# A change to a kernel

A Trainium2 kernel in raw Bass. Each change is traced through the code before it is run; then its result is given, and at the end why.

## The inputs

The reference program's inputs, by name, type and shape:

~~~text
x: float32 [16, 128, 256]
ctx_2048: float32 [16, 128, 256]
mask_BxSxS2_ff0: float32 [16, 128, 128]
g_xattn: float32 [4]
g_ffn: float32 [4]
L0_xattn_Wq: float32 [512, 256]
L0_xattn_Wk: float32 [256, 64]
L0_xattn_Wv: float32 [256, 64]
L0_xattn_Wsk: float32 [256, 64]
L0_xattn_Wsv: float32 [256, 64]
L0_xattn_Wo: float32 [256, 256]
L0_ffn_router_w: float32 [8, 256]
L0_ffn_w1: float32 [8, 256, 128]
L0_ffn_w2: float32 [8, 256, 128]
L0_ffn_w3: float32 [8, 128, 256]
L1_xattn_gamma: float32 []
L1_ffn_gate_w: float32 [8, 256]
L1_ffn_expert_w: float32 [8, 256, 256]
L1_ffn_expert_b: float32 [8, 256]
L2_xattn_wq: float32 [256, 256]
L2_xattn_bq: float32 [256]
L2_xattn_wk: float32 [256, 256]
L2_xattn_bk: float32 [256]
L2_xattn_wv: float32 [256, 256]
L2_xattn_bv: float32 [256]
L2_xattn_wo: float32 [256, 256]
L2_xattn_bo: float32 [256]
L2_ffn_factors: float32 [8, 256, 256]
L2_ffn_bias: float32 [256]
L3_ffn_w12: float32 [8, 256, 256]
L3_ffn_w3: float32 [8, 256, 128]
L3_ffn_router_w: float32 [8, 256]
L3_ffn_expert_bias: float32 [8]
L3_ffn_sw1: float32 [1024, 256]
L3_ffn_sw2: float32 [1024, 256]
L3_ffn_sw3: float32 [256, 1024]
~~~

## The kernel

This version passes the check below. Parts that the changes do not touch are left out, as marked.

~~~python
import numpy as np
from contextlib import ExitStack
import concourse.bass as bass
from concourse import mybir
F32 = mybir.dt.float32
BF16 = mybir.dt.bfloat16
F32R = mybir.dt.float32r
U32 = mybir.dt.uint32
I32 = mybir.dt.int32
ALU = mybir.AluOpType
ACT = mybir.ActivationFunctionType
AX = mybir.AxisListType
NB = 16
T = 128
C = 256
NC = C // 128
# ... lines 17 to 40 left out
    def __init__(self, sem, per, credit=0, base=0):
        self.sem, self.per, self.credit = sem, per, base + credit
        self.given = credit
    def at(self, item, k):
        return item * self.per + (k + self.credit)
def bass_program(nc, a, out, n_stages=8):
    ctx = ExitStack()
    with ctx:
# ... lines 49 to 55 left out
        def bank(n, k=1):
            return psum[:, 512 * n:512 * (n + k)]
# ... lines 58 to 72 left out
        xn = sb("xn", [128, 2, 2, C])
# ... lines 74 to 89 left out
        PT = sb("PT", [128, 12 * 512])
# ... lines 91 to 93 left out
        ctxT = sb("ctxT", [128, 2, NC, T])
# ... lines 95 to 175 left out
        qpad = sb("qpad", [128, 16, 32])
# ... lines 177 to 191 left out
        def over(at, name, shape, dt=F32):
            return nc.alloc_sbuf_tensor_at(name, shape, dt, offset=at)
        W7 = 12288
        w7h = over(arena_at, "w7h", [128, W7], F32R)
        w7l = over(early, "w7l", [128, W7], F32R)
# ... lines 197 to 206 left out
        W7C = W7 // NB
        w7_raw01 = over(parts_at, "w7_raw", [128, 2, W7C])
        w7_raw2 = over(ebias_at, "w7_raw2", [128, W7C])
        cnat_more = over(cparts_at, "cnat_more", [128, 2, C])
        ctx_rows = [cnat[:, 0], cnat[:, 1], cnat_more[:, 0], cnat_more[:, 1]]
        w7_raw = [w7_raw01[:, 0], w7_raw01[:, 1], w7_raw2[:], PT[:, 4096:4096 + W7C]]
# ... lines 213 to 296 left out
        def stage_flags(s, names, n_items=NB):
            for n, per, credit in names:
                count = NB // 2 if n[-1] in "01" else NB if (n, per, credit) in LN else n_items
                if (n, credit) not in shared:
                    shared[n, credit] = [sem(n + (f"_{credit}" if credit else "")), 0]
                entry = shared[n, credit]
                f[s, n] = Flag(entry[0], per, credit, entry[1])
                entry[1] += per * count
        given = set()
        def give(eng, keys):
            for key in keys:
                fl = f.get(key)
                if fl and fl.given and (key[1], fl.given) not in given:
                    given.add((key[1], fl.given))
                    eng.sem_inc(fl.sem, fl.given)
        LN = [("stats", 1, 0), ("mv", 1, 0), ("veps", 1, 0), ("rstd", 1, 0), ("xn", 1, 0)]
        stage_flags(0, [
            ("ctx_loaded0", 16, 0), ("ctx_loaded1", 16, 0),
            ("stats", 1, 0), ("mv", 1, 0), ("veps", 1, 0), ("rstd", 1, 0), ("xn", 1, 0), ("xnT_psum", 1, 0), ("xnT", 1, 0),
            ("qkv_psum", 1, 0), ("qkv", 2, 0), ("qparts", 4, 0), ("kparts", 4, 0), ("placed", len(VALUE_ROWS), 0),
            ("kT_psum", 1, 0), ("qT_psum", 2, 0), ("qkT", 3, 0),
            ("sq", 5, 0), ("mx", 5, 0), ("mparts", 4, 0), ("mxT_psum", 1, 0), ("mxT", 1, 0),
            ("st", 4, 0), ("p", 4, 0), ("pv", 1, 0), ("pvc", 1, 0), ("pvT", 1, 0), ("rden", 1, 0), ("on", 1, 0), ("oT_psum", 1, 0), ("oT", 1, 0), ("y", 1, 0)])
        UP_RING, DISTANCE = 4, 3
        def ff_flags(s):
            names = LN + [("xnT_psum", 1, 0), ("xnT", 1, 0), ("y", {3: 4, 5: 1, 7: 8}[s], 4 if s == 7 else 0),
                          ("acc", {3: 17, 5: 1, 7: 1}[s], {3: 8, 5: 2, 7: 2}[s])]
            if s == 5:
                names += [("bias", 4, 0)]
            else:
                names += [("lg_psum", 1, 0), ("lg", 1, 1), ("xnTh", 1, 0), ("xnTl", 1, 0)]
            if s == 3:
                names += [("route", 7, 0), ("tanh", 1, 0), ("mparts", 4, 0), ("mxT_psum", 1, 0), ("mxT", 1, 0), ("pv", 1, 0)]
            if s == 7:
                names += [(n, 8, 0) for n in ("hh", "hl", "up", "silu")] + [("h", 8, UP_RING)]
            stage_flags(s, names, NB // 2)
        STEPS_R = 13
        def per_tile(name, per=1):
            return Flag(sem(name), per)
        fr_stats, fr_mv, fr_rstd, fr_xn = per_tile("fr_stats"), per_tile("fr_mv"), per_tile("fr_rstd", 3), per_tile("fr_xn")
        fr_xT_psum, fr_xT, fr_lg_psum, fr_lg = per_tile("fr_xT_psum"), per_tile("fr_xT"), per_tile("fr_lg_psum"), per_tile("fr_lg")
        route = per_tile("fr_route", STEPS_R)
        th_ready, place_psum = per_tile("th_ready"), per_tile("place_psum")
        count_psum, table_ready, zeroed = sem("count_psum"), sem("table_ready"), sem("zeroed")
        scattered = [sem(f"scattered{k}") for k in range(4)]
        gathered = [sem(f"gathered{k}") for k in range(4)]
        combined, summed, weighed = per_tile("combined"), per_tile("summed"), per_tile("weighed", 2)
        xt_in = [sem(f"xt_in{k}") for k in range(8)]
        y_out = [sem(f"y_out{k}") for k in range(3)]
        R7 = Flag(route.sem, 18, 0, STEPS_R * (NB // 2))
        th7, place7 = Flag(th_ready.sem, 1, 0, NB // 2), Flag(place_psum.sem, 1, 0, NB // 2)
        r7_stats, r7_mv, r7_rstd, r7_xn = (Flag(fl.sem, n, 0, NB * fl.per) for fl, n in ((fr_stats, 2), (fr_mv, 2), (fr_rstd, 4), (fr_xn, 2)))
        r7_xT_psum, r7_xT, r7_lg_psum, r7_lg = (Flag(fl.sem, 1, 0, NB) for fl in (fr_xT_psum, fr_xT, fr_lg_psum, fr_lg))
        combined7, summed7 = Flag(combined.sem, 1, 0, NB), Flag(summed.sem, 1, 0, NB)
        tile_flags = ["xT_psum", "xT", "xTl", "up", "silu", "uh", "qT_psum", "hh", "hl", "pvT", "pvc"]
        stage_flags(1, [(n, 1, 0) for n in tile_flags], N_TILES)
        tile_flags7 = ["xT_psum", "xT", "qT_psum", "q_psum", "k_psum", "pvc", "pvT", "mxT_psum", "oT", "oT_psum", "on"]
        stage_flags(2, LN + [("parts", 4, 0), ("q_stored0", 16, 0), ("q_stored1", 16, 0), ("v_loaded0", 16, 0), ("v_loaded1", 16, 0), ("v", 1, 0),
                             ("sq", 4, 0), ("mx", 4, 0), ("mparts", 4, 0), ("mxT_psum", 1, 0), ("mxT", 2, 0), ("st", 8, 0), ("p", 8, 0),
                             ("pv", 1, 0), ("rden", 1, 0), ("on", 1, 0)])
        sel2_in = sem("sel2_in")
        k_in2, q_in2 = ([sem(f"{n}_in2_{u}") for u in range(3)] for n in "kq")
        ff_flags(3)
        stage_flags(4, LN + [("ctx_loaded0", 16, 0), ("ctx_loaded1", 16, 0), ("msk_loaded0", 32, 0), ("msk_loaded1", 32, 0), ("msk", 2, 0), ("quant", 6, 0), ("xT_psum", 1, 0), ("xT", 1, 0), ("q_psum", 1, 0), ("k_psum", 1, 0),
                             ("qdve", 3, 0), ("k", 2, 0), ("qT_psum", 1, 0), ("qT", 1, 0), ("sq", 1, 0), ("mx", 2, 0), ("mparts", 4, 0),
# ... lines 362 to 368 stand in the diff
            def __init__(self, st, base, names, weights, buffers):
                self.st, self.base = st, base
                (self.t_psum, self.t_high, self.t_low, self.u_psum, self.u_silu, self.u_h, self.h_psum, self.h_high, self.h_low,
                 self.d_psum, self.d_out) = (f[st, n] for n in names)
                self.wh, self.wl = weights
                self.xt, self.xTh, self.xTl, self.silt, self.ht, self.hTh, self.hTl, self.yt = buffers
            def loaded(self, j):
                return 16 * (j // 8 + 1 + (self.base and (N_TILES - j % 8 + 7) // 8))
            def stored(self, n):
                return 16 * (n + self.base * (N_TILES // 3))
        L1 = TileLoop(1, 0, tile_flags, (w1h, w1l), (xt, xTh, xTl, silt, ht, hTh1, hTl1, yt))
        L7 = TileLoop(8, 1, tile_flags7, (w7h, w7l), (xt7, xTh7, xTl7, silt7, ht7, hTh7, hTl7, yt7))
        ends[0] = (x_done.sem, NB)
        ends[1] = (L1.d_out.sem, L1.d_out.at(N_TILES, 0))
        for s in (3, 5, 7):
            fl = f[s, "acc"]
            ends[s] = (fl.sem, fl.at(NB // 2, 0))
        for n, s in enumerate((2, 4, 6)):
            ends[s] = (x_done.sem, NB * (n + 2))
        block = ctx.enter_context(nc.Block())
        def plain(eng):
            eng.sem_inc(waited, 1)
        def s0_sp_first(sp):
            for b in range(2):
                sp.dma_start(ctxT[:, b], a["ctxT"][:, b]).then_inc(f[0, f"ctx_loaded{b}"].sem, 16)
        def s0_sp(sp):
            F = lambda n: f[0, n]
            def load(b, s):
                sp.dma_start(ctxT[:, s], a["ctxT"][:, b]).then_inc(F(f"ctx_loaded{s}").sem, 16)
            def clear(q, half):
                if q > 0 or half > 0:
                    sp.wait_ge(zeroed, 32 * q + 16 * half)
                else:
                    sp.wait_ge(zero_ready, 2)
                e = TOP_E // 2
                if q < NB:
                    rows = xs[0:TOP_E * REGION].rearrange("(e q p) d -> q p e d", e=TOP_E, p=T)[q]
                else:
                    rows = xs[TOP_E * REGION:].rearrange("(e p) d -> p e d", p=T)
                sp.dma_start(rows[:, e * half:e * (half + 1)], qpad[:, 0:8].rearrange("p h w -> p (h w)").unsqueeze(1).to_broadcast([T, e, C])).then_inc(zeroed, 16)
            def weights(k):
                m = 10240 // W13_PIECES
                sp.dma_start(arena[:, m * k:m * (k + 1)], a["w13"][:, m * k:m * (k + 1)]).then_inc(w_loaded[1], 16)
            def behind(b, k):
                sp.wait_ge(F("mx").sem, F("mx").at(b, k))
            for n in range(NB):
                sp.wait_ge(F("qkv_psum").sem, F("qkv_psum").at(n, 1))
                if n < NB - 2:
                    load(n + 2, n % 2)
                if n >= 1:
# ... lines 419 to 486 left out
        def front_route(dve, q, k, gate):
# ... lines 488 to 502 left out
            elif k == 2:
                o = V.tensor_tensor(dl[:], v8[:, :, 1:2], v8[:, :, 0:1], ALU.subtract)
# ... lines 505 to 548 left out
        def front_table(dve, k, counts, base):
# ... lines 550 to 559 left out
            elif k == 2:
                o = V.tensor_scalar(n, n_tiles[:, 3], MAGIC, float(T), ALU.subtract, ALU.mult)
# ... lines 562 to 577 left out
        def result_rows(dve, k, base):
# ... lines 579 to 582 left out
            if k == 0:
                o = V.tensor_tensor(shift, upto, n, ALU.subtract)
            elif k == 1:
                o = V.tensor_tensor(n_tiles[:, 3], shift, region0, ALU.subtract)
# ... lines 587 to 598 left out
        def unit_low(dve, e):
            k = slice(UNIT * e, UNIT * (e + 1))
            dve.wait_ge(w1_high, e + 1)
            nc.vector.tensor_tensor(w1l[:, k], arena[:, k], w1h[:, k].bitcast(F32), ALU.subtract).then_inc(w1_low, 1)
# ... lines 603 to 636 left out
        def ln_stats(s, dve, b, slot, i4):
            F = lambda n: f[s, n]
            nc.vector.bn_stats(stats[:, i4], x[:, b]).then_inc(F("stats").sem, 1)
            dve.wait_ge(F("stats").sem, F("stats").at(b, 1))
            plain(dve)
            nc.vector.bn_aggr(mv[:, i4], stats[:, i4]).then_inc(F("mv").sem, 1)
        def ln_apply(s, dve, b, i4, out_):
            F = lambda n: f[s, n]
            dve.wait_ge(F("rstd").sem, F("rstd").at(b, 1))
            nc.vector.tensor_scalar(out_, x[:, b], mv[:, i4, 0:1], rstd[:, i4], ALU.subtract, ALU.mult).then_inc(F("xn").sem, 1)
        def rstd_step(st, pool):
            F = lambda n: f[st, n]
            def rs(b, s):
                pool.wait_ge(F("mv").sem, F("mv").at(b, 1))
                plain(pool)
                nc.gpsimd.tensor_scalar(veps[:, s], mv[:, s, 1:2], EPS_LN, None, ALU.add).then_inc(F("veps").sem, 1)
                pool.wait_ge(F("veps").sem, F("veps").at(b, 1))
                nc.gpsimd.tensor_tensor(rstd[:, s], veps[:, s], minus_half[:], ALU.pow).then_inc(F("rstd").sem, 1)
            return rs
        def pool_stage(st, pool):
            rs = rstd_step(st, pool)
            step = 4 if st % 2 else 2
            with pool.Fori(0, NB // step) as i:
                for u in range(step):
                    rs(i * step + u, u)
        def split3(V, eng, src, dst, res, fl, item, k0=0):
            if V is nc.gpsimd:
                plain(eng)
            V.tensor_copy(dst(0), src).then_inc(fl.sem, 1)
            eng.wait_ge(fl.sem, fl.at(item, k0 + 1))
            V.tensor_tensor(res, src, dst(0), ALU.subtract).then_inc(fl.sem, 1)
            eng.wait_ge(fl.sem, fl.at(item, k0 + 2))
            if V is nc.gpsimd:
                plain(eng)
            V.tensor_copy(dst(1), res).then_inc(fl.sem, 1)
            eng.wait_ge(fl.sem, fl.at(item, k0 + 3))
            V.tensor_tensor(dst(2), res, dst(1), ALU.subtract).then_inc(fl.sem, 1)
        def pipeline(eng, first, body, last, ahead=1, n_items=NB):
# ... lines 675 to 677 left out
            with eng.Fori(0, loops) as i:
# ... lines 679 to 684 left out
        def s0_turns(eng, body):
# ... lines 686 to 689 left out
        def s0_dve(dve):
# ... lines 691 to 702 left out
            def q_rest(n, s):
                wait("qparts", n, 1)
                V.tensor_tensor(rv, q_view(s), qp(s, 0, 1).rearrange("p h o d -> p h (o d)"), ALU.subtract).then_inc(F("qparts").sem, 1)
            def q_low(n, s):
# ... lines 707 to 709 left out
                V.tensor_tensor(qp(s, 5, 1).rearrange("p h o d -> p h (o d)"), rv, qp(s, 1, 1).rearrange("p h o d -> p h (o d)"), ALU.subtract).then_inc(F("qparts").sem, 1)
# ... lines 711 to 731 left out
            def body(i, s, half_i):
# ... lines 733 to 747 left out
                if among(m):
# ... lines 749 to 751 left out
                    ln_stats(0, dve, m, None, s)
# ... lines 753 to 762 left out
                if among(m):
                    ln_apply(0, dve, m, s, xn[:, s, 0])
# ... lines 765 to 855 left out
        def s0_pe(pe):
# ... lines 857 to 862 left out
            def transpose_xn(m, s):
                wait("xn", m, 1)
                if known(m):
                    wait("qkv", m - 1, 2)
                for c in range(NC):
                    t = nc.tensor.transpose(bank(0)[:, 128 * c:128 * (c + 1)], xn[:, s, 0, 128 * c:128 * (c + 1)], ident[:])
                t.then_inc(F("xnT_psum").sem, 1)
            def project(m, s, turn):
                wait(f"ctx_loaded{s}", turn, 16)
# ... lines 872 to 874 left out
                for c in range(NC):
                    t = MM(bank(0)[:, 0:384], ctxT[:, s, c], w0c[:, c], start=False, stop=(c == NC - 1), skip_group_check=True)
# ... lines 877 to 891 left out
            def scores(b, s, k):
# ... lines 893 to 898 left out
                for e in range(2):
                    h = slice(64 * e, 64 * e + 64)
                    MM(bank(4 + e)[:, 0:m * w].rearrange("p (u w) -> p u w", w=w), ohq0[h], mskq[h, mk:mk + w].unsqueeze(1).to_broadcast([64, m, w]), start=True, stop=False, skip_group_check=True)
                for u, (qb, j) in enumerate(fill):
                    k0 = QUERY_WINDOWS[qb][0]
                    for e in range(2):
                        h = slice(64 * e, 64 * e + 64)
                        t = MM(bank(4 + e)[:, u * w:(u + 1) * w], qTs[s][h, j, qb].rearrange("p g q -> p (g q)"), kTs[s][h, j, k0:k0 + w], start=False, stop=True, skip_group_check=True)
                t.then_inc(F("sq").sem, 1)
            def key_scores(p, s, r):
# ... lines 909 to 912 left out
                for pieces in groups:
                    for j in range(4):
                        for r0, m, qb, k0 in pieces:
                            for e in range(2):
                                h = slice(64 * e, 64 * e + 64)
                                o = 128 * (4 * r + j) + r0
                                MM(bank(6 + e)[r0:r0 + m, 128 * j:128 * (j + 1)], ext0[h, o:o + m], mxq0[h, qb], start=(j == 0), stop=False, skip_group_check=True)
                    for j in range(4):
                        for r0, m, qb, k0 in pieces:
                            for e in range(2):
                                h = slice(64 * e, 64 * e + 64)
# ... lines 924 to 1016 left out
        def s0_pool(pool):
            F = lambda n: f[0, n]
            P = nc.gpsimd
            rs = rstd_step(0, pool)
# ... lines 1021 to 1023 left out
            def k_split(n, s):
# ... lines 1025 to 1033 left out
                P.tensor_tensor(kr, kf, kp(0), ALU.subtract).then_inc(S.sem, 1)
# ... lines 1035 to 1038 left out
                P.tensor_tensor(kp(4), kr, kp(3), ALU.subtract).then_inc(S.sem, 1)
# ... lines 1040 to 1053 left out
            def body(i, s, half_i):
# ... lines 1055 to 1057 left out
                if among(m):
                    rs(m, s)
# ... lines 1060 to 1071 left out
        def stage_over(eng, s):
            if s > 0:
                eng.wait_ge(*ends[s - 1])
        MAGIC = 1.5 * 2 ** 23
        def quant(dve, src, dst, sc, tmp, fl, item, k0, amax_done=False):
# ... lines 1077 to 1089 left out
            V.tensor_scalar(dst, tmp, MAGIC, None, ALU.subtract).then_inc(fl.sem, 1)
# ... lines 1091 to 1093 left out
        def s4_weight_quant(dve, i):
# ... lines 1095 to 1113 left out
            elif k == 5:
                t = V.tensor_scalar(dst, tmp, MAGIC, None, ALU.subtract)
# ... lines 1116 to 1152 left out
        def ff_apply(st, dve, p, s):
            for u in range(2):
                ln_apply(st, dve, 2 * p + u, 2 * s + u, xn[:, s, u])
        def ff_front_pe(st, pe, p, s):
            F = lambda n: f[st, n]
            pe.wait_ge(F("xn").sem, F("xn").at(2 * p + 1, 1))
            for c in range(NC):
                for u in range(2):
                    t = nc.tensor.transpose(bank(0)[:, 256 * c + 128 * u:256 * c + 128 * (u + 1)], xn[:, s, u, 128 * c:128 * (c + 1)], ident[:])
# ... lines 1162 to 1180 left out
        def router_step(st, dve, p, s, k):
# ... lines 1182 to 1205 left out
            elif name == "index":
# ... lines 1207 to 1209 left out
                if st != 7:
                    t = V.tensor_tensor(dl[:], v8[:, :, 1:2], v8[:, :, 0:1], ALU.subtract)
# ... lines 1212 to 1236 left out
        def low_x(st, dve, b, s):
            F = lambda n: f[st, n]
            dve.wait_ge(F("xnTh").sem, F("xnTh").at(b, 1))
            nc.vector.tensor_tensor(xnTl[:, s], xnT[:, s], xnTh[:, s].bitcast(F32), ALU.subtract).then_inc(F("xnTl").sem, 1)
# ... lines 1241 to 1268 left out
        def pair_xn(n):
            return xnD[:, n] if n < HALF else xn[:, n % 2]
# ... lines 1271 to 1274 left out
        def pair_apply(dve, n):
            for u in range(2):
                ln_apply(7, dve, 2 * n + u, 2 * pair_slot(n) + u, pair_xn(n)[:, u])
        def pair_rstd(pool, n):
            rs = rstd_step(7, pool)
            for u in range(2):
                rs(2 * n + u, 2 * pair_slot(n) + u)
        def pair_transpose(pe, n):
            F = lambda k: f[7, k]
            pe.wait_ge(F("xn").sem, F("xn").at(2 * n + 1, 1))
# ... lines 1285 to 1454 left out
        def s7_pe(pe):
# ... lines 1456 to 1458 left out
            def up(b, j):
                pe.wait_ge(F("h").sem, F("h").at(b, j - UP_RING + 1))
                for v in range(2):
                    o = bank(2 + j % UP_RING)[:, 256 * v:256 * (v + 1)]
                    for c in range(NC):
                        k = UP + 512 * j + 256 * c + 128 * v
                        wh, wl = w7h[:, k:k + 128], w7l[:, k:k + 128]
# ... lines 1466 to 1469 left out
            def down(b, i):
# ... lines 1471 to 1474 left out
                wh, wl = w7h[:, k:k + C], w7l[:, k:k + C]
# ... lines 1476 to 1542 left out
        def s7_dve(dve):
# ... lines 1544 to 1549 left out
            def low(b, i):
                dve.wait_ge(F("hh").sem, F("hh").at(b, i + 1))
                V.tensor_tensor(hTl[:, i % 4], hTf[:, i % 4], hTh[:, i % 4].bitcast(F32), ALU.subtract).then_inc(F("hl").sem, 1)
# ... lines 1553 to 1603 left out
        def s7_pool(pool):
            pair_rstd(pool, 1)
            way_rstd(pool, 4)
            way_rstd(pool, 5)
            pair_rstd(pool, 2)
# ... lines 1609 to 1612 left out
            pair_rstd(pool, 3)
            group_scatter(pool, 1, range(4), SCATTER_AT[1])
            group_scatter(pool, 2, range(4), SCATTER_AT[2])
            pair_rstd(pool, 4)
# ... lines 1617 to 1620 left out
            for t in range(NB):
                if t in (1, 7, 12):
                    pair_rstd(pool, {1: 5, 7: 6, 12: 7}[t])
                gather(pool, t, got7, combined7)
        def tiles_sp(sp, L):
            def load(j):
                if j < N_TILES:
                    sl = j % 8
                    if j >= 8:
                        sp.wait_ge(L.t_psum.sem, L.t_psum.at(j - 8, 1))
                    row = sp.value_load(table[0:1, 0, j:j + 1], min_val=0, max_val=TOP_E * REGION + (TOP_E - 1) * T)
                    sp.dma_start(L.xt[:, sl], xs[bass.ds(row, T)]).then_inc(xt_in[sl], 16)
# ... lines 1633 to 1638 left out
            for j in range(6):
                load(j)
            if L.st == 1:
                sp.dma_start(wq_n, a["w4n"].rearrange("p (w o c) -> p w o c", w=2, o=2)).then_inc(w_loaded[4], 16)
            for j in range(N_TILES):
                load(j + 6)
# ... lines 1645 to 1737 left out
        def tiles_dve(dve, L):
            V = nc.vector
            def low(j):
                if j < N_TILES:
                    dve.wait_ge(L.t_high.sem, L.t_high.at(j, 1))
                    V.tensor_tensor(L.xTl[:, j % 2], bank(j % 2)[:, 0:256].rearrange("p (c t) -> p c t", c=NC), L.xTh[:, j % 2].bitcast(F32), ALU.subtract).then_inc(L.t_low.sem, 1)
# ... lines 1744 to 1751 left out
            for j in range(N_TILES + 1):
# ... lines 1753 to 1755 left out
                if 0 <= j - 1:
                    dve.wait_ge(L.h_high.sem, L.h_high.at(j - 1, 1))
                    V.tensor_tensor(L.hTl[:, (j - 1) % 2], bank(4 + (j - 1) % 2)[:, 0:128], L.hTh[:, (j - 1) % 2].bitcast(F32), ALU.subtract).then_inc(L.h_low.sem, 1)
# ... lines 1759 to 1761 left out
                if L.st == 1 and n_stages > 4 and 10 <= j < 10 + 28:
# ... lines 1763 to 1838 left out
        def s3_pool(pool):
            F = lambda n: f[3, n]
            P = nc.gpsimd
            rs = rstd_step(3, pool)
            def weight_parts(n, s):
# ... lines 1844 to 1850 left out
                P.tensor_tensor(cwr[:], two, cwp[:, s, :, 0], ALU.subtract).then_inc(M.sem, 1)
# ... lines 1852 to 1856 left out
                P.tensor_tensor(cwp[:, s, :, 6:9], bc(cwr[:].unsqueeze(2), [128, 2, 3, TOP_E]), cwp[:, s, :, 3:6], ALU.subtract).then_inc(M.sem, 1)
            def deviations(n):
                for u in range(2):
                    rs(2 * n + u, 2 * (n % 2) + u)
# ... lines 1861 to 1866 left out
            if n_stages > 4:
                rs4 = rstd_step(4, pool)
                for b in range(2):
                    rs4(b, b)
        def quantise_x(dve, b, s):
            dve.wait_ge(f[4, "xn"].sem, f[4, "xn"].at(b, 1))
            quant(dve, xn[:, s, 0], qx[:], qsc[:, s], qt_f[:], f[4, "quant"], b, 0)
        def s3_dve(dve):
            F = lambda n: f[3, n]
            def split_weights(j):
                dve.wait_ge(w3_high, j + 1)
                cols = slice(512 * j, 512 * (j + 1))
                nc.vector.tensor_tensor(w3l[:, :, cols], w3e[:, :, cols], w3h[:, :, cols].bitcast(F32), ALU.subtract).then_inc(w3_low, 1)
# ... lines 1880 to 1890 left out
            def body(b):
# ... lines 1892 to 1895 left out
                for j in range(4):
# ... lines 1897 to 1919 left out
                    elif n_stages > 4:
                        if j == 0:
                            ln_stats(4, dve, 0, None, 0)
                            ln_stats(4, dve, 1, None, 1)
                        if j == 1:
                            nc.vector.tensor_scalar(fb[:], fb[:], float(8.0 ** 0.5) / 128.0, None, ALU.mult)
                            nc.vector.tensor_copy(ident_r[:], ident[:]).then_inc(prep_w.sem, 1)
                            ln_apply(4, dve, 0, 0, xn[:, 0, 0])
                            ln_apply(4, dve, 1, 1, xn[:, 1, 0])
# ... lines 1929 to 2004 left out
        def normalise(V, eng, n, s):
            fl = f[2, "rstd"]
            eng.wait_ge(fl.sem, fl.at(n, 1))
            if V is nc.gpsimd:
                plain(eng)
            V.tensor_scalar(xn[:, s, 0], x[:, n], mv[:, s, 0:1], rstd[:, s], ALU.subtract, ALU.mult).then_inc(f[2, "xn"].sem, 1)
        def operands(V, eng, n, s):
            fl, stored = f[2, "xn"], f[2, f"q_stored{s}"]
            eng.wait_ge(fl.sem, fl.at(n, 1))
            if n >= 2:
                eng.wait_ge(stored.sem, stored.at(n // 2 - 1, 16))
            split3(V, eng, xn[:, s, 0], lambda r: xparts[:, s, r], xres[:], f[2, "parts"], n)
        def s2_pool(pool):
            F = lambda n: f[2, n]
            P = nc.gpsimd
            rs = rstd_step(2, pool)
# ... lines 2021 to 2033 left out
            def body(i, s):
# ... lines 2035 to 2046 left out
                if inside(n):
                    rs(n, 1 - s)
# ... lines 2049 to 2057 left out
        def s2_dve(dve):
# ... lines 2059 to 2076 left out
            def body(i, s):
# ... lines 2078 to 2081 left out
                if inside(n):
                    if n >= 2:
                        wait("xn", n - 2, 1)
                    combine(dve, n)
                    dve.wait_ge(combined.sem, combined.at(n, 1))
                    ln_stats(2, dve, n, None, 1 - s)
# ... lines 2088 to 2100 left out
            if n_stages > 4:
# ... lines 2102 to 2195 left out
        def s4_sp(sp):
            F = lambda n: f[4, n]
            def load(b, s):
                sp.dma_start(ctxT[:, s], a["ctxT"][:, b]).then_inc(F(f"ctx_loaded{s}").sem, 16)
                sp.dma_start(msk[:, s, 0], a["mask"][:, b]).then_inc(F(f"msk_loaded{s}").sem, 16)
                sp.dma_start(msk[:, s, 1], a["maskT"][:, b]).then_inc(F(f"msk_loaded{s}").sem, 16)
            load(0, 0)
            load(1, 1)
            with sp.Fori(0, NB // 2 - 1) as i:
                for u in range(2):
# ... lines 2206 to 2208 left out
                    load(i * 2 + (u + 2), u)
        def turns(eng, first, body, last):
# ... lines 2211 to 2216 left out
            with eng.Fori(0, NB // 2 - 2) as i:
# ... lines 2218 to 2223 left out
        def s4_pool(pool):
            F = lambda n: f[4, n]
            P = nc.gpsimd
            rs = rstd_step(4, pool)
            def split(b, s, turn, wait=True):
# ... lines 2229 to 2235 left out
                P.tensor_tensor(mskp[:, s, :, 1], msk[:, s], mskp[:, s, :, 0].bitcast(F32), ALU.subtract).then_inc(F("msk").sem, 1)
# ... lines 2237 to 2254 left out
            def body(pp, p, b, n, m, s, turn):
                if m is not None:
                    rs(m, s)
# ... lines 2258 to 2266 left out
                if isinstance(b, int) and b == NB - 2 and n_stages > 5:
                    rs5 = rstd_step(5, pool)
# ... lines 2269 to 2272 left out
        def s5_pool(pool):
            F = lambda n: f[5, n]
            rs = rstd_step(5, pool)
            for b in range(2, NB // 2):
                for u in range(2):
                    rs(2 * b + u, 2 * (b % 2) + u)
        def s4_dve(dve):
# ... lines 2280 to 2283 left out
            def scale(b, s):
# ... lines 2285 to 2289 left out
                for e in range(2):
                    t = V.tensor_tensor(qpad[:].rearrange("p (g e r) w -> p g e r w", e=2, r=4)[:, :, e, :, 16 * e:16 * e + 16],
# ... lines 2292 to 2312 left out
            def body(pp, p, b, n, m, s, turn):
                if m is not None:
                    ln_stats(4, dve, m, None, s)
# ... lines 2316 to 2324 left out
                if m is not None:
                    ln_apply(4, dve, m, s, xn[:, s, 0])
                if isinstance(b, int) and b == NB - 1 and n_stages > 5:
# ... lines 2328 to 2334 left out
                if isinstance(b, int) and b == NB - 2 and n_stages > 5:
# ... lines 2336 to 2349 left out
        def s4_act(act):
# ... lines 2351 to 2391 left out
            def last():
                copy_o(NB - 2)
                if n_stages > 5:
# ... lines 2395 to 2398 left out
        def s4_pe(pe):
# ... lines 2400 to 2408 left out
            def project_values(b, s, turn):
                wait(f"ctx_loaded{s}", turn, 16)
                for c in range(2):
                    MM(bank(1)[:, C:2 * C], ctxT[:, s, c], wvT[:, c], start=(c == 0), stop=(c == 1))
            def project_keys(s):
                for g in range(2):
                    for c in range(2):
                        t = MM(bank(2)[:, 128 * g:128 * (g + 1)], wkT[:, c, g], ctxT[:, s, c], start=(c == 0), stop=(c == 1))
# ... lines 2417 to 2422 left out
            def transpose_q(b):
                wait("qdve", b, 3)
                qv = qpad[:].rearrange("p h d -> p (h d)")
# ... lines 2426 to 2467 left out
                if n is not None:
                    project_values(n, 1 - s, turn + s)
                wait("msk", b, 2)
                wait("p", b, -1)
                add_mask(s, 0, 0)
                if pp is not None:
                    transpose_o(pp)
                wait("p", b, 0)
                add_mask(s, 0, 1)
                if pp is not None:
                    output(pp)
                wait("k", b, 2)
                wait("qT", b, 1)
                for g in range(4):
                    for r in range(4):
                        t = MM(bank(4 + r)[:, 128 * g:128 * (g + 1)], qT4[32 * r:32 * r + 32, s, g], kT4[32 * r:32 * r + 32, s, g // 2], start=False, stop=True, skip_group_check=True)
                t.then_inc(F("sq").sem, 1)
                if p is not None:
                    values(p, 1 - s)
                if n is not None:
                    transpose_x(n)
                    project_keys(1 - s)
                    project(n)
                for k in range(2):
                    wait("mx", b, k + 1)
                    add_mask(s, 1, k)
                wait("mparts", b, 4)
                plain(pe)
                nc.tensor.transpose(bank(0).bitcast(BF16)[0:48, 0:128], mxp4[:].rearrange("p r h -> p (r h)"), identb[:]).then_inc(F("mxT_psum").sem, 1)
                if p is not None:
                    transpose_values(p)
                wait("mxT", b, 1)
                for r in range(4):
                    for g in range(4):
                        MM(bank(4 + r)[:, 128 * g:128 * (g + 1)], sel4[:, 4 * r + g], mxq4[:], start=False, stop=False, skip_group_check=True)
                if n is not None:
                    transpose_q(n)
                for g in range(4):
                    for r in range(4):
                        t = MM(bank(4 + r)[:, 128 * g:128 * (g + 1)], kT4[32 * r:32 * r + 32, s, g // 2], qT4[32 * r:32 * r + 32, s, g], start=False, stop=True, skip_group_check=True)
                t.then_inc(F("st").sem, 1)
            def last():
                if n_stages > 5:
                    ff_front_pe(5, pe, 0, 0)
                transpose_o(NB - 2)
                output(NB - 2)
                values(NB - 1, 1)
                transpose_values(NB - 1)
                transpose_o(NB - 1)
                output(NB - 1)
# ... lines 2518 to 2523 stand in the diff
            return f[6, RAW_SLOTS[b % 4]]
# ... lines 2525 to 2531 stand in the diff
                sp.dma_start(w7_raw[b % 4], a["w7"][:, b * W7C:(b + 1) * W7C]).then_inc(raw_in(b).sem, 16)
            for b in range(2):
                load(b)
                load_rows(b)
                load_w(b)
            sp.wait_ge(fsum_ready, 8)
# ... lines 2538 to 2573 stand in the diff
                    dve.wait_ge(x_done.sem, 3 * NB + 2)
                    pair_stats(dve, 0)
        def s6_act(act):
            F = lambda n: f[6, n]
            for b in range(NB):
                act.wait_ge(F("s_psum").sem, F("s_psum").at(b, 1))
                nc.scalar.activation(sgm[:, b % 2], bank(2 + b % 2).rearrange("p (n m) -> p n m", n=2), ACT.Sigmoid, scale=float(T) ** -0.5).then_inc(F("s").sem, 1)
                act.wait_ge(raw_in(b).sem, raw_in(b).at(b // 4, 16))
                nc.scalar.copy(w7h[:, b * W7C:(b + 1) * W7C], w7_raw[b % 4]).then_inc(F("w7_high").sem, 1)
        def s6_pe(pe):
            F = lambda n: f[6, n]
            MM = nc.tensor.matmul
            def scores(b):
                pe.wait_ge(F("xn").sem, F("xn").at(b, 1))
                pe.wait_ge(rows_in(b).sem, rows_in(b).at(b // 4, 16))
                for n in range(2):
                    t = MM(bank(2 + b % 2)[:, C * n:C * (n + 1)], xn[:, b % 2, 0, 128 * n:128 * (n + 1)], ctx_rows[b % 4], start=True, stop=True)
                t.then_inc(F("s_psum").sem, 1)
            scores(0)
            for b in range(NB):
                if b + 1 < NB:
# ... lines 2595 to 2605 stand in the diff
        c_in = [sem("c_in0"), sem("c_in1")]
        c_parts = Flag(sem("c_parts"), 4)
        c_out = [sem("c_out0"), sem("c_out1")]
        def ctx_split(pool, fetch):
            def one(b, u, turn):
                first = isinstance(b, int) and b < 2
                last = isinstance(b, int) and b >= NB - 2
                pool.wait_ge(c_in[u], turn * 16 + 16)
                plain(pool)
                if not first:
                    pool.wait_ge(c_out[u], turn * 16)
                split3(nc.gpsimd, pool, cnat[:, u], lambda n: cparts[:, u, n], cres[:], c_parts, b)
                pool.wait_ge(c_parts.sem, c_parts.at(b, 4))
                pool.dma_start(kscr[b].rearrange("r p n -> p r n"), cparts[:, u]).then_inc(c_out[u], 16)
                if not last:
                    fetch(b + 2, u)
            return one
        @block.sync
        def _(sp):
            sp.dma_start(x[:, 0:2], a["x"][:, 0:2]).then_inc(loaded_x[0], 16)
            for t, name in ((w0x, "w0x"), (w0c, "w0c")):
                sp.dma_start(t, a[name]).then_inc(loaded_c, 16)
            s0_sp_first(sp)
            sp.wait_ge(loaded_c, LOADS_0)
            sp.dma_start(ext0[:, 0:2400], a["ext0"].bitcast(BF16)).then_inc(loaded_s0, 16)
            sp.dma_start(w0o, a["w0o"]).then_inc(loaded_s0, 16)
            sp.dma_start(x[:, 2:NB], a["x"][:, 2:NB]).then_inc(loaded_x[1], 16)
            sp.dma_start(tri[:], a["tri"].bitcast(BF16)).then_inc(loaded_route, 16)
            for t, name in ((steer, "steer"), (wr, "wr"), (iota8, "iota8")):
                sp.dma_start(t[:], a[name]).then_inc(loaded_route, 16)
            for t, name in ((sbias, "sbias"), (bkc, "bkc"), (fb, "fb")):
                sp.dma_start(t[:], a[name]).then_inc(loaded_later, 16)
            sp.dma_start(rows4[:, 0:3], a["rows4"]).then_inc(loaded_later, 16)
            sp.dma_start(eb_n[:], a["eb"]).then_inc(eb_in, 16)
            s0_sp(sp)
            if n_stages > 1:
                tiles_sp(sp, L1)
            if n_stages > 2:
                s2_sp(sp)
                sp.dma_start(wkT, a["wkT"]).then_inc(w_loaded[3], 16)
                sp.dma_start(wvT, a["wvT"]).then_inc(w_loaded[3], 16)
                sp.dma_start(sel4, a["sel4"].bitcast(BF16)).then_inc(w_loaded[3], 16)
            if n_stages > 3:
                stage_over(sp, 3)
                sp.dma_start(factors, a["w5"]).then_inc(w_loaded[5], 16)
            if n_stages > 4:
                sp.wait_ge(f[3, "y"].sem, f[3, "y"].at(NB // 2 - 2, 4))
                s4_sp(sp)
                stage_over(sp, 5)
            if n_stages > 6:
                s6_sp(sp)
            if n_stages > 7:
                tiles_sp(sp, L7)
            done = sem("stored")
            for q in range(4):
                if n_stages == 8:
                    sp.wait_ge(f[7, "acc"].sem, f[7, "acc"].at(2 * q + 2, 0))
                    sp.wait_ge(combined7.sem, combined7.at(4 * q + 3, 1))
                else:
                    sp.wait_ge(*ends[n_stages - 1])
# ... lines 2666 to 2668 left out
        def _(act):
# ... lines 2670 to 2682 left out
            for s, prog in enumerate((None, lambda: tiles_act(act, L1), lambda: s2_act(act), lambda: s3_act(act), lambda: s4_act(act),
                                      lambda: s5_act(act), lambda: s6_act(act), lambda: s7_act(act))):
                if 0 < s < n_stages:
# ... lines 2686 to 2693 left out
        def _(dve):
# ... lines 2695 to 2697 left out
            V.memset(qpad[:], 0.0)
# ... lines 2699 to 2713 left out
            V.tensor_copy(identb[:], ident[:])
            dve.wait_ge(gates_ready, 1)
            V.tensor_scalar(half[:, 0], gates[:], 0.5, None, ALU.mult)
            V.tensor_scalar(half[:, 1], gates[:], -0.5, None, ALU.mult)
            V.tensor_scalar(gs5[:], gates[:, 6:7], float(8.0 ** -0.5), None, ALU.mult)
            V.tensor_tensor(gg[:], gates[:, 1:2], gates[:, 8:9], ALU.mult).then_inc(G.sem, 1)
            dve.wait_ge(G.sem, 1)
            s0_dve(dve)
            if n_stages > 1:
                stage_over(dve, 1)
                dve.wait_ge(loaded_later, LOADS_1)
                tiles_dve(dve, L1)
            if n_stages > 2:
                stage_over(dve, 2)
                s2_dve(dve)
            if n_stages > 3:
                stage_over(dve, 3)
                s3_dve(dve)
            if n_stages > 4:
                stage_over(dve, 4)
                dve.wait_ge(G.sem, 2)
                dve.wait_ge(v4_ready, 2)
                s4_dve(dve)
            if n_stages > 5:
                stage_over(dve, 5)
                s5_dve(dve)
            if n_stages > 6:
                stage_over(dve, 6)
                s6_dve(dve)
            if n_stages > 7:
                stage_over(dve, 7)
                s7_dve(dve)
        @block.gpsimd
        def _(pool):
            P = nc.gpsimd
            P.memset(v0[:, 1], 0.0).then_inc(zero_ready, 1)
            pool.wait_ge(zero_ready, 2)
            P.memset(ebias[:].bitcast(F32), 0.0).then_inc(eb_split.sem, 1)
            def fetch(b, u):
                pool.dma_start(cnat[:, u], a["ctx"][:, b]).then_inc(c_in[u], 16)
            def bias_split():
                pool.wait_ge(eb_in, 16)
                split3(P, pool, eb_n[:], lambda r: eb_p[:, r], eb_r[:], eb_split, 0)
                pool.wait_ge(eb_split.sem, 5)
                pool.dma_start(escr.rearrange("r (p n) -> p r n", p=128), eb_p[:]).then_inc(eb_out, 16)
            def bias_rows():
                pool.wait_ge(eb_out, 16)
                for r in range(9):
                    pool.dma_start(ebias[8 * r:8 * r + 8, 0:C], escr[r % 3].rearrange("(e n) -> e n", e=TOP_E)).then_inc(eb_loaded, 16)
            s0_pool(pool)
            fetch(0, 0)
            fetch(1, 1)
            for s in range(1, n_stages):
                if s == 7:
                    pair_rstd(pool, 0)
                if s != 4:
                    stage_over(pool, s)
                if s == 1:
                    s1_pool(pool, ctx_split(pool, fetch), bias_split, bias_rows)
                elif s == 2:
                    s2_pool(pool)
                elif s == 3:
                    s3_pool(pool)
                elif s == 7:
                    s7_pool(pool)
                elif s == 4:
# ... lines 2780 to 2785 stand in the diff
                    nc.gpsimd.memset(v4, 0.0).then_inc(v4_ready, 1)
                    pool.wait_ge(v4_ready, 1)
                    nc.gpsimd.memset(v4[:, :, :, 16:17], 1.0).then_inc(v4_ready, 1)
        @block.tensor
        def _(pe):
            pe.wait_ge(loaded_c, LOADS_0)
            pe.wait_ge(prep_w.sem, 1)
            give(pe, [(7, "y")])
            s0_pe(pe)
            for s, prog in enumerate((None, lambda: tiles_pe(pe, L1), lambda: (s4_weights_pe(pe) if n_stages > 4 else None, s2_pe(pe)), lambda: s3_pe(pe), lambda: s4_pe(pe),
                                      lambda: s5_pe(pe), lambda: s6_pe(pe), lambda: s7_pe(pe))):
                if 0 < s < n_stages:
                    if s == 5:
                        pe.wait_ge(f[4, "fin"].sem, f[4, "fin"].at(NB - 1, 1))
                    elif s != 4:
                        stage_over(pe, s)
                    if s in (1, 3):
                        pe.wait_ge(w_loaded[1], 16 * W13_PIECES)
                        pe.wait_ge(loaded_later, LOADS_1)
                        pe.wait_ge(loaded_route, LOADS_R)
                    if s == 3:
                        pe.wait_ge(eb_loaded, 144)
                    if s == 4:
                        pe.wait_ge(w_loaded[3], 48)
                    if s == 5:
                        pe.wait_ge(fsum_ready, 8)
                    if s == 7:
                        pe.wait_ge(f[6, "w7_low"].sem, NB)
                    prog()
LOADS_0 = 16 * (2 + 2 + 4)
LOADS_1 = 16 * 4
LOADS_R = 16 * 4
W13_PIECES = 16
def layouts(inp):
    def bf16(v):
        u = np.ascontiguousarray(v, np.float32).view(np.uint32).astype(np.uint64)
        return ((u + 0x7FFF + ((u >> 16) & 1)) >> 16).astype(np.uint16)
    def back(bits):
        return (bits.astype(np.uint32) << 16).view(np.float32)
    def chunks(w):
        return np.ascontiguousarray(w.reshape(NC, 128, -1).transpose(1, 0, 2))
    d = {}
    d["x"] = np.ascontiguousarray(inp["x"].transpose(1, 0, 2))
    d["ctxT"] = np.ascontiguousarray(inp["ctx_2048"].reshape(NB, T, NC, 128).transpose(3, 0, 2, 1))
    d["ident"] = np.eye(128, dtype=np.float32)
    g = np.concatenate([inp["g_xattn"], inp["g_ffn"], inp["L1_xattn_gamma"].reshape(1)])
    d["gates"] = np.ascontiguousarray(np.broadcast_to(g, (128, 9)))
    wq = inp["L0_xattn_Wq"].reshape(2 * C, HK0, G0, D0).transpose(0, 2, 1, 3).reshape(2 * C, C)
    d["w0x"] = chunks(np.concatenate([wq[C:], inp["L0_xattn_Wk"], inp["L0_xattn_Wv"]], 1))
# ... lines 2835 to 2918 left out
~~~

## The check

Each version is built for the chip and then run in the instruction-level simulator with its race detector on. The run must end, and the outputs must be finite and agree with the reference within bounds. A version can fail by a data race, a semaphore race, a deadlock, NaN or inf, wrong values, a read of memory that it has not written, or a refusal by the build. The simulator fills memory that was never written with NaN and refuses most reads of bytes that still belong to an earlier tile.

## Change 1, to the kernel above

~~~diff
--- before.py
+++ after.py
@@ -362,7 +362,7 @@
                              ("mxT_psum", 1, 0), ("mxT", 1, 0), ("st", 1, 0), ("p", 2, 2), ("pv", 1, 0), ("pvc", 1, 0), ("pvT", 1, 0), ("rden", 1, 0), ("on", 1, 0),
                              ("oquant", 6, 0), ("oT_psum", 1, 0), ("oT", 1, 0), ("y", 1, 0), ("fin", 2, 0)])
         ff_flags(5)
-        stage_flags(6, LN + [("w7_raw0", 16, 0), ("w7_raw1", 16, 0), ("msk_loaded0", 16, 0), ("msk_loaded1", 16, 0), ("q_stored0", 16, 0), ("q_stored1", 16, 0), ("w7_high", 1, 0), ("w7_low", 1, 0), ("ctx_loaded0", 16, 0), ("ctx_loaded1", 16, 0), ("rows_loaded0", 16, 0), ("rows_loaded1", 16, 0), ("s_psum", 1, 0), ("s", 1, 0), ("y", 1, 0)])
+        stage_flags(6, LN + [("w7_raw0", 16, 0), ("w7_raw1", 16, 0), ("msk_loaded0", 16, 0), ("msk_loaded1", 16, 0), ("q_stored0", 16, 0), ("q_stored1", 16, 0), ("w7_high", 1, 0), ("w7_low", 1, 0), ("ctx_loaded0", 16, 0), ("ctx_loaded1", 16, 0), ("v_loaded0", 16, 0), ("v_loaded1", 16, 0), ("rows_loaded0", 16, 0), ("rows_loaded1", 16, 0), ("s_psum", 1, 0), ("s", 1, 0), ("y", 1, 0)])
         ff_flags(7)
         stage_flags(8, [(n, 1, 0) for n in tile_flags7], N_TILES)
         class TileLoop:
@@ -2518,6 +2518,11 @@
             turns(pe, first, body, last)
         RAW_SLOTS = ("w7_raw0", "w7_raw1", "msk_loaded0", "msk_loaded1")
         ROW_SLOTS = ("rows_loaded0", "rows_loaded1", "q_stored0", "q_stored1")
+        CTX_SLOTS = ("ctx_loaded0", "ctx_loaded1", "v_loaded0", "v_loaded1")
+        ctx_more = qpad[:].rearrange("p h w -> p (h w)").rearrange("p (s c t) -> p s c t", s=2, c=NC)
+        ctx_cols = [ctxT[:, 0], ctxT[:, 1], ctx_more[:, 0], ctx_more[:, 1]]
+        def cols_in(b):
+            return f[6, CTX_SLOTS[b % 4]]
         def rows_in(b):
             return f[6, ROW_SLOTS[b % 4]]
         def raw_in(b):
@@ -2525,7 +2530,7 @@
         def s6_sp(sp):
             F = lambda n: f[6, n]
             def load(b):
-                sp.dma_start(ctxT[:, b % 2], a["ctxT"][:, b]).then_inc(F(f"ctx_loaded{b % 2}").sem, 16)
+                sp.dma_start(ctx_cols[b % 4], a["ctxT"][:, b]).then_inc(cols_in(b).sem, 16)
             def load_rows(b):
                 sp.dma_start(ctx_rows[b % 4], a["ctx"][:, b]).then_inc(rows_in(b).sem, 16)
             def load_w(b):
@@ -2538,36 +2543,50 @@
             for b in range(2, 4):
                 load_rows(b)
                 load_w(b)
+                load(b)
             stage_over(sp, 6)
-            for b in range(NB - 2):
-                if b < NB - 4:
-                    sp.wait_ge(F("s_psum").sem, F("s_psum").at(b, 1))
-                    load_rows(b + 4)
-                    sp.wait_ge(F("w7_low").sem, F("w7_low").at(b, 1))
-                    load_w(b + 4)
+            for b in range(NB - 4):
+                sp.wait_ge(F("s_psum").sem, F("s_psum").at(b, 1))
+                load_rows(b + 4)
                 sp.wait_ge(F("y").sem, F("y").at(b, 1))
-                load(b + 2)
+                load(b + 4)
+                sp.wait_ge(F("w7_low").sem, F("w7_low").at(b, 1))
+                load_w(b + 4)
         sgm = PT[:, 5120:6144].rearrange("p (s n m) -> p s n m", s=2, n=2)
+        def w7_rest(V, eng, b):
+            w = slice(b * W7C, (b + 1) * W7C)
+            eng.wait_ge(f[6, "w7_high"].sem, f[6, "w7_high"].at(b, 1))
+            if b > 0:
+                eng.wait_ge(f[6, "w7_low"].sem, f[6, "w7_low"].at(b - 1, 1))
+            V.tensor_tensor(w7l[:, w], w7_raw[b % 4], w7h[:, w].bitcast(F32), ALU.subtract).then_inc(f[6, "w7_low"].sem, 1)
+        def s6_pool(pool):
+            rs = rstd_step(6, pool)
+            for b in range(4):
+                rs(b, b)
+            for b in range(NB):
+                if b + 4 < NB:
+                    rs(b + 4, b % 4)
+                if b % 2:
+                    w7_rest(nc.gpsimd, pool, b)
         def s6_dve(dve):
             F = lambda n: f[6, n]
             def apply(b):
-                ln_apply(6, dve, b, b % 2, xn[:, b % 2, 0])
-            for b in range(2):
+                ln_apply(6, dve, b, b % 4, xn[:, b % 2, 0])
+            for b in range(3):
                 ln_stats(6, dve, b, None, b)
             apply(0)
-            ln_stats(6, dve, 2, None, 0)
+            ln_stats(6, dve, 3, None, 3)
             apply(1)
             for b in range(NB):
                 if b < NB - 2:
                     dve.wait_ge(F("s_psum").sem, F("s_psum").at(b, 1))
                     apply(b + 2)
-                if b < NB - 3:
-                    ln_stats(6, dve, b + 3, None, (b + 3) % 2)
+                if b < NB - 4:
+                    ln_stats(6, dve, b + 4, None, b % 4)
                 if n_stages > 7 and b == NB - 2:
                     pair_apply(dve, 0)
-                w = slice(b * W7C, (b + 1) * W7C)
-                dve.wait_ge(F("w7_high").sem, F("w7_high").at(b, 1))
-                nc.vector.tensor_tensor(w7l[:, w], w7_raw[b % 4], w7h[:, w].bitcast(F32), ALU.subtract).then_inc(F("w7_low").sem, 1)
+                if b % 2 == 0:
+                    w7_rest(nc.vector, dve, b)
                 dve.wait_ge(F("y").sem, F("y").at(b, 1))
                 nc.vector.scalar_tensor_tensor(x[:, b], bank(4 + b % 2)[:, 0:C], gates[:, 3:4], x[:, b], ALU.mult, ALU.add).then_inc(x_done.sem, 1)
                 if n_stages > 7 and b == NB - 3:
@@ -2595,11 +2614,11 @@
                     scores(b + 1)
                 elif n_stages > 7:
                     pair_transpose(pe, 0)
-                pe.wait_ge(F(f"ctx_loaded{b % 2}").sem, F(f"ctx_loaded{b % 2}").at(b // 2, 16))
+                pe.wait_ge(cols_in(b).sem, cols_in(b).at(b // 4, 16))
                 pe.wait_ge(F("s").sem, F("s").at(b, 1))
                 pe.wait_ge(x_done.sem, b + (3 * NB - 1))
                 for n in range(2):
-                    t = MM(bank(4 + b % 2)[:, 0:C], ctxT[:, b % 2, n], sgm[:, b % 2, n], start=(n == 0), stop=(n == 1))
+                    t = MM(bank(4 + b % 2)[:, 0:C], ctx_cols[b % 4][:, n], sgm[:, b % 2, n], start=(n == 0), stop=(n == 1))
                 t.then_inc(F("y").sem, 1)
             if n_stages > 7:
                 pair_logits(pe, 0)
@@ -2780,6 +2799,8 @@
                     s4_pool(pool)
                 elif s == 5:
                     s5_pool(pool)
+                elif s == 6:
+                    s6_pool(pool)
                 else:
                     pool_stage(s, pool)
                 if s == 3:
~~~

### Trace

1. The diff, hunk by hunk.
   - Stage 6 flags: `v_loaded0/1` (16 per item) are added.
   - `CTX_SLOTS`, `ctx_more` over `qpad`, `ctx_cols` and `cols_in`: four context slots.
   - `s6_sp`: `load(b)` goes to slot `b % 4`, loads 2 and 3 are issued early, and the loop has NB-4 trips.
   - `w7_rest` is new, with waits on `w7_high` and on the previous `w7_low`.
   - `s6_pool` is new: it does `rs` on four slots and the odd `w7_rest`.
   - `s6_dve`: four LN slots, even `w7_rest` only.
   - `s6_pe`: reads `ctx_cols[b % 4]` and waits at `b // 4`.
   - The dispatch calls `s6_pool` for stage 6.

2. Flags. `count = NB // 2 if n[-1] in "01"` gives a reserve of 8 × 16 = 128 per name. Stage 6 now makes four loads per slot, 64 counts. Would a later stage start from a base that is not reached? `ff_flags(7)` and the stage 8 list name neither `ctx_loaded` nor `v_loaded`, so no later wait uses the base. The base of `v_loaded` in stage 6 is 128, from the stage 2 list. The increments in stage 2 are left out. The names already have semaphores, so none is added.

3. `ctx_more`. `qpad` is [128, 16, 32], so 512 elements per partition = 2 × 2 × 128. Each slot [128, 2, 128] matches `ctxT[:, s]`. Stage 4 uses `qpad` for queries (`transpose_q`, `scale`). SP runs `stage_over(sp, 5)`, which waits on `ends[4]`, before `s6_sp`, and then `fsum_ready` 8, so loads 2 and 3 come after stage 4. No printed stage 5 line touches `qpad`.

4. Context reuse. `load(b + 4)` waits for `y` at b, counted by the last matmul that reads `ctx_cols[b % 4]`. For b=0: y(0), then load 4 into slot 0. For b=11: y(11), then load 15 into slot 3. PE at b=15 waits for `at(3, 16)` = base + 64, the fourth load of slot 3. Two loads in flight on one semaphore do not occur, since y(b) comes after the PE wait for load b. That closes it.

5. LN slots. DVE does stats 0, 1, 2, apply 0, stats 3, apply 1. In the loop it does apply(b+2), then stats(b+4) into slot b % 4. Is slot 0 overwritten while still read? At b=0, stats(4) comes after apply(0) on the same engine, and apply(0) waited for `rstd` at 0, so the Pool read of `mv` slot 0 had ended. Pool writes `rstd` slot 0 for item 4 only after `mv` at 4, counted behind apply(0) on VectorE, whose queue is strict FIFO per the Trainium skill's PSUM page. Stage 3 already uses slots 0 to 3. Items 12 to 15 get stats at b=8 to 11 and apply at b=10 to 13.

6. w7 residue, first trips. DVE at b=0: `w7_high` at 0, writes the piece, `w7_low` becomes base+1. Pool: rs(0..3), rs(4), rs(5) (stats(5) is DVE b=1), then `w7_rest` 1 waits for `w7_low` base+1 and makes it base+2. DVE b=2 waits for base+2. The increments of the two engines alternate through waits, so no count can be met by a different pair. Both inputs and `w7l` are SBUF, legal for Pool. `load_w(b + 4)` waits for `w7_low` at b, which comes after the copy on ACT and the subtraction.

7. Middle trip, b=6. DVE needs apply(8): `rstd` at 8 comes from Pool b=4, which follows Pool's `w7_rest` 3; that needs `w7_low` at 2 from DVE b=2. DVE's own `w7_rest` 6 needs Pool's piece 5, behind rs(9), whose stats DVE issued at b=5. All sources are earlier, so it advances.

8. End of the stage on DVE, with n_stages = 8.
   - b=13: `apply(15)`; piece 13 belongs to Pool; y(13); then `x_done` and `pair_stats(dve, 0)`. `apply(15)` precedes these stats in program order, so pair 0 reuses the slots only after the last stage 6 reader is issued, whatever `pair_slot(0)` is.
   - b=14: neither `b < NB - 2` nor `b < NB - 4` holds. `if n_stages > 7 and b == NB - 2: pair_apply(dve, 0)` runs. Only after it comes `if b % 2 == 0: w7_rest(nc.vector, dve, b)`.

9. What does `pair_apply(dve, 0)` wait for? It calls `ln_apply(7, dve, 0, ...)`, whose first line is `dve.wait_ge(F("rstd").sem, F("rstd").at(b, 1))`. The `rstd` base of stage 7 is the stage 6 base + 16, so it needs one count beyond the sixteen of stage 6. The printed source is `if s == 7: pair_rstd(pool, 0)` in the Pool block, the trip after `s6_pool(pool)` in the same `for s` loop.

10. Can Pool leave `s6_pool` before DVE passes that wait? The last trip of `s6_pool` is b=15: `w7_rest(nc.gpsimd, pool, 15)`. It waits for `w7_high` at 15, which ACT can reach, and for `w7_low` at (14, 1), which is base + 15. Pieces 0 to 13 give base + 14. The fifteenth count comes only from piece 14, which is DVE's at b=14, placed after `pair_apply`. Each wait is in its engine's own instruction stream, so Pool cannot skip to `pair_rstd`.

11. The loop is closed: DVE waits for `rstd` of pair 0; Pool issues that only after piece 15; piece 15 waits for piece 14; piece 14 sits behind the DVE wait. In the old code Pool ran `pool_stage(6, pool)`, which waits for `mv` and `veps` only, so it reached `pair_rstd` without needing piece 14. No other engine counts `w7_low`, and `rstd` has no credit.

12. Remaining places. The `xn` slots keep their `s_psum` wait. SP's last trip b=11 needs y(11) and `w7_low` at 11, both before the block. PE's last scores need xn(15), from DVE b=13. None of them breaks the cycle or adds a race on printed lines.

13. Weighing. The cycle at b=14 does not depend on timing: it follows from program order on two engines and a missing fifteenth count. No data or semaphore race was found ahead of it; the unseen stage 2 count of `v_loaded` and unseen uses of `qpad` stay small doubts. The forecast is that the run stops near the end of stage 6 with DVE on `rstd` and Pool on `w7_low`.

Verdict before the run: it deadlocks (chance of passing: 3 in 100).

### Result

The version deadlocked.

~~~text
DeadlockException: Deadlock detected!
simulate(): machine quiescent with 18 timeline(s) still parked — deadlock:
  Core 0: DVE waits for PL, PL waits for DVE.
  The program has branches, so an instruction said to be still to come may never run.
  Core 0: DVE is stuck at I-7493 (TensorScalarPtr, kernel.py:646): rstd (Sem131) is 96 and must be >= 97. PL I-11174 (TensorTensor, kernel.py:654) would add 1, but comes
~~~

## Trying a fix

Step 11 found this: DVE's line 646 is `ln_apply` for pair 0; 96 counts end stage 6, and Pool's `rstd` at line 654 supplies the 97th. The message is cut after "but comes". Piece 14 must precede `pair_apply`, keeping the engine split intact.

~~~diff
--- before.py
+++ after.py
@@ -2584,8 +2584,8 @@
                 if b < NB - 4:
                     ln_stats(6, dve, b + 4, None, b % 4)
+                if b % 2 == 0:
+                    w7_rest(nc.vector, dve, b)
                 if n_stages > 7 and b == NB - 2:
                     pair_apply(dve, 0)
-                if b % 2 == 0:
-                    w7_rest(nc.vector, dve, b)
                 dve.wait_ge(F("y").sem, F("y").at(b, 1))
                 nc.vector.scalar_tensor_tensor(x[:, b], bank(4 + b % 2)[:, 0:C], gates[:, 3:4], x[:, b], ALU.mult, ALU.add).then_inc(x_done.sem, 1)
~~~

Piece 14 needs only piece 13 and `w7_high` 14. Piece 15 needs `s_psum` 15, which PE issues at b=14 from xn(15) of DVE b=13, so Pool reaches `pair_rstd(pool, 0)`. The last y then follows piece 15 through `pair_transpose`, which covers the raw slots in stage 7. No count changes. Unseen uses of `qpad` late in the kernel remain the main risk. Chance of passing: 86 in 100.

The patched version passed the check.

The run confirms that the swap ends the deadlock and that no race or wrong value shows in the simulator; the patched version was not run on a chip. It cures the fault and keeps every part of the change. `pair_apply(dve, 0)`, and with it item 14's residual add, waits until Pool has issued piece 15. That order comes from the change, which puts the odd pieces ahead of `pair_rstd(pool, 0)` on Pool; the swap only lets the wait be met. Any late use of `qpad` would be on lines left out, as the forecast grants.

## Why change 1 failed

The rule comes from the code and the message: each engine's waits stand in program order, so an engine must not wait for a count ahead of work that the giver of that count needs first. Before the change Pool ran `pool_stage(6, pool)`, which waits only on `mv` and `veps`, and all pieces were VectorE's. The Trainium skill's hang page lists an unsatisfiable set of semaphore waits as a usual cause of a hang, so a chip would hang too (not run).

The trace in hindsight. The forecast of the trace was right. Steps 8 to 11 hold and decided it. Steps 2 and 3 rest partly on left-out lines (the stage 2 increments of `v_loaded`, whether any uses `qpad`). The patched version keeps both changes and passes the check, which settles those doubts for the simulator only.

To carry over. When part of one engine's work moves to another and the pieces are chained by a semaphore, walk the trips on both engines, the last ones included, and check whether a wait placed before one's piece needs an increment that the other issues only after a later piece.
